# A change to a kernel

A Trainium2 kernel in Tile for eight cores. Each change is traced through the code before it is run; then its result is given, and at the end why.

## The inputs

From the reference program:

~~~python
kernel_name = 'mk_macaron_d1_jaxref_r4_0318c1'
_drawn_inputs = setup_float32
def setup_float32(seed: int=0):
    np.random.seed(seed)
    _w = jnp.asarray
    def _L0_attn_setup():
        import jax, jax.numpy as jnp
        import numpy as np
        NUM_HEADS = 16
        ROPE_BASE = 10000.0
        QK_GAIN_INIT = 12.0
        EPS = 1e-06
        ROPE_MASK = jnp.asarray(np.tile([1.0, 0.0], NUM_HEADS // 2), dtype=jnp.float32)
        def _rope_cos_sin(seqlen, head_dim, dtype):
            half = head_dim // 2
            inv_freq = ROPE_BASE ** (-jnp.arange(0, half, dtype=jnp.float32) / half)
            theta = jnp.arange(seqlen, dtype=jnp.float32)[:, None] * inv_freq[None, :]
            return (jnp.cos(theta).astype(dtype), jnp.sin(theta).astype(dtype))
        def _apply_rope(t, cos, sin):
            d2 = t.shape[-1] // 2
            t1, t2 = (t[..., :d2], t[..., d2:])
            c = cos[None, :, None, :]
            s = sin[None, :, None, :]
            return jnp.concatenate([t1 * c - t2 * s, t1 * s + t2 * c], axis=-1)
        def _unit_norm(t):
            return t * jax.lax.rsqrt(jnp.sum(t * t, axis=-1, keepdims=True) + EPS)
        key = jax.random.key(0)
        k0, k1, k2 = jax.random.split(key, 3)
        B, S, Dm = (2, 512, 512)
        x = jax.random.normal(k0, (B, S, Dm), dtype=jnp.float32)
        w_qkv = jax.random.normal(k1, (Dm, 3 * Dm), dtype=jnp.float32) * Dm ** (-0.5)
        w_out = jax.random.normal(k2, (Dm, Dm), dtype=jnp.float32) * Dm ** (-0.5)
        q_gain = jnp.full((NUM_HEADS,), QK_GAIN_INIT, dtype=jnp.float32)
        return {'x': x, 'w_qkv': w_qkv, 'w_out': w_out, 'q_gain': q_gain}
    _L0_attn_in = _L0_attn_setup()
    def _L0_ffn_setup():
        import jax, jax.numpy as jnp
        import numpy as np
        DIM_IN = 512
        DIM_HIDDEN = 2048
        key = jax.random.key(0)
        k_x, k_g, k_u, k_d = jax.random.split(key, 4)
        s_in = 1.0 / np.sqrt(DIM_IN)
        s_hid = 1.0 / np.sqrt(DIM_HIDDEN)
        x = jax.random.normal(k_x, (4, 512, DIM_IN), dtype=jnp.float32)
        w_gate = jax.random.uniform(k_g, (DIM_HIDDEN, DIM_IN), jnp.float32, -s_in, s_in)
        w_up = jax.random.uniform(k_u, (DIM_HIDDEN, DIM_IN), jnp.float32, -s_in, s_in)
        w_down = jax.random.uniform(k_d, (DIM_IN, DIM_HIDDEN), jnp.float32, -s_hid, s_hid)
        return {'x': x, 'w_gate': w_gate, 'w_up': w_up, 'w_down': w_down}
    _L0_ffn_in = _L0_ffn_setup()
    _d = {'L0_attn_x': _L0_attn_in['x'], 'L0_attn_w_qkv': _L0_attn_in['w_qkv'], 'L0_attn_w_out': _L0_attn_in['w_out'], 'L0_attn_q_gain': _L0_attn_in['q_gain'], 'L0_ffn_w_gate': _L0_ffn_in['w_gate'], 'L0_ffn_w_up': _L0_ffn_in['w_up'], 'L0_ffn_w_down': _L0_ffn_in['w_down']}
    _x0 = _d['L0_attn_x']
    _d['L0_attn_x'] = jax.random.normal(jax.random.fold_in(jax.random.key(0), 1), (8, 512, 512), dtype=_x0.dtype)
    del _x0
    return _d
def setup_float32(seed=0):
    import zlib
    import numpy as np
    out = dict(_drawn_inputs(seed))
    spreads = {'L0_attn_q_gain': (12.0, 0.2)}
    factors = {}
    for name, (base, spread) in spreads.items():
        noise = np.random.default_rng([zlib.crc32(name.encode()), seed]).standard_normal(out[name].shape)
        drawn = base * np.exp(spread * noise) if base else spread * noise
        out[name] = jnp.asarray(drawn.astype(out[name].dtype))
    for name, factor in factors.items():
        out[name] = (out[name] * factor).astype(out[name].dtype)
    return out
def setup_inputs():
    return {k: jnp.asarray(v).astype(jnp.bfloat16) for k, v in setup_float32(0).items()}
~~~

## The kernel

This version passes the check below.

~~~python
import numpy as np
import ml_dtypes
import concourse.bass as bass
from concourse import mybir
BF = mybir.dt.bfloat16
F32 = mybir.dt.float32
I32 = mybir.dt.int32
ACT = mybir.ActivationFunctionType
ALU = mybir.AluOpType
AX = mybir.AxisListType
NH, D, S, DM, DH = 16, 32, 512, 512, 2048
def input_shard_spec():
    return {"L0_attn_x": (("core_a", "core_b", "hbm"), None, None)}
def _tables():
    half = D // 2
    inv = (10000.0 ** (-np.arange(half, dtype=np.float32) / np.float32(half))).astype(np.float32)
    th = np.arange(S, dtype=np.float32)[:, None] * inv[None, :]
    c, s = np.cos(th), np.sin(th)
    tab = np.concatenate([c, c, -s, s], axis=1).astype(np.float32)
    tab = tab.reshape(4, 128, 64).transpose(1, 0, 2)
    return np.ascontiguousarray(tab.astype(ml_dtypes.bfloat16))
def kernel(tc, ins, outs):
    nc = tc.nc
    out = outs[0]
    x = ins["L0_attn_x"]
    v, act, pe, gp = nc.vector, nc.scalar, nc.tensor, nc.gpsimd
    ident_d = nc.inline_tensor(np.eye(128, dtype=np.float32).astype(ml_dtypes.bfloat16))
    rope_d = nc.inline_tensor(_tables())
    with tc.sbuf_pool(name="const", bufs=1) as cp, tc.sbuf_pool(name="work", bufs=2) as wp, \
         tc.psum_pool(name="pffn", bufs=3) as pffn, tc.psum_pool(name="pst", bufs=1) as pst, \
         tc.psum_pool(name="pmm", bufs=3) as pmm:
        xs = cp.tile([128, 4, DM], BF, name="xs")
        for hf in range(2):
            nc.sync.dma_start(out=xs[:, 2 * hf:2 * hf + 2, :],
                              in_=x[0, 256 * hf:256 * hf + 256, :].rearrange("(t p) d -> p t d", p=128))
        ident = cp.tile([128, 128], BF, name="ident")
        nc.scalar.dma_start(out=ident[:], in_=ident_d[:, :])
        rope = cp.tile([128, 4, 64], BF, name="rope")
        nc.scalar.dma_start(out=rope[:], in_=rope_d[:, :, :])
        gain = cp.tile([128, NH], BF, name="gain")
        nc.scalar.dma_start(out=gain[:], in_=ins["L0_attn_q_gain"][None, :].to_broadcast([128, NH]))
        wg = [cp.tile([128, 4, 512], BF, name=f"wg{c}") for c in range(4)]
        wu = [cp.tile([128, 4, 512], BF, name=f"wu{c}") for c in range(4)]
        for c in range(4):
            for w, src in ((wg, "L0_ffn_w_gate"), (wu, "L0_ffn_w_up")):
                nc.sync.dma_start_transpose(out=w[c][:], in_=ins[src][512 * c:512 * c + 512, :])
        wd = [cp.tile([128, 4, 512], BF, name=f"wd{c}") for c in range(4)]
        for c in range(4):
            nc.sync.dma_start_transpose(out=wd[c][:], in_=ins["L0_ffn_w_down"][:, 512 * c:512 * c + 512])
        wqkv = cp.tile([128, 4, 3 * DM], BF, name="wqkv")
        nc.sync.dma_start(out=wqkv[:], in_=ins["L0_attn_w_qkv"].rearrange("(k p) n -> p k n", p=128))
        wo = cp.tile([128, 4, DM], BF, name="wo")
        nc.sync.dma_start(out=wo[:], in_=ins["L0_attn_w_out"].rearrange("(k p) n -> p k n", p=128))
        vaug = cp.tile([128, 4, NH, 33], BF, name="vaug")
        gp.memset(vaug[:], 1.0)
        qT = cp.tile([128, 4, S], BF, name="qT")
        kT = cp.tile([128, 4, S], BF, name="kT")
        x1 = cp.tile([128, 4, DM], F32, name="x1")
        x2 = cp.tile([128, 4, DM], F32, name="x2")
        mine = [cp.tile([128, DM], BF, name=f"mine{b}") for b in range(4)]
        every = [cp.tile([128, 8, DM], BF, name=f"every{b}") for b in range(4)]
        nhalf = cp.tile([128, 1], F32, name="nhalf")
        gp.memset(nhalf[:], -0.5)
        def ln(src, b, nm):
            st = wp.tile([128, 6], F32, name="st")
            mv = wp.tile([128, 2], F32, name="mv")
            rs = wp.tile([128, 1], F32, name="rs")
            v.bn_stats(st[:], src[:, b, :])
            v.bn_aggr(mv[:], st[:])
            gp.tensor_scalar(rs[:], mv[:, 1:2], 1e-5, 1.0, op0=ALU.add, op1=ALU.mult)
            gp.tensor_tensor(rs[:], rs[:], nhalf[:], ALU.pow)
            xn = wp.tile([128, DM], BF, name="xn")
            v.tensor_scalar(xn[:], src[:, b, :], mv[:, 0:1], rs[:], op0=ALU.subtract, op1=ALU.mult)
            yield
            ps = pmm.tile([128, 4, 128], BF, name="tp", tag="mm")
            for k in range(4):
                pe.transpose(ps[:, k, :], xn[:, 128 * k:128 * k + 128], ident[:])
            act.copy(nm, ps[:])
            yield
        def ffn(xnT, blocks, silu, store):
            n = 128 * len(blocks)
            m = 512 // n
            gT = wp.tile([128, 16, n], BF, name=f"gT{n}")
            for j in range(16 // m):
                pg = pffn.tile([128, m, n], F32, name="pg", tag="f")
                pu = pffn.tile([128, m, n], F32, name="pu", tag="f")
                for w, p in ((wg, pg), (wu, pu)):
                    for i in range(m):
                        hb = m * j + i
                        for k in range(4):
                            pe.matmul(p[:, i, :], w[hb // 4][:, k, 128 * (hb % 4):128 * (hb % 4) + 128], xnT[:, k, :],
                                      start=k == 0, stop=k == 3)
                    if w is wg:
                        yield
                sg = wp.tile([128, m, n], BF, name="sg")
                if silu:
                    act.activation(sg[:], pg[:], ACT.Silu)
                    v.tensor_tensor(gT[:, m * j:m * j + m, :], sg[:], pu[:], ALU.mult)
                else:
                    act.activation(sg[:], pg[:], ACT.Tanh, scale=0.5)
                    sh = wp.tile([128, m, n], BF, name="sh")
                    v.scalar_tensor_tensor(sh[:], sg[:], 1.0, pg[:], op0=ALU.add, op1=ALU.mult)
                    v.tensor_tensor(gT[:, m * j:m * j + m, :], sh[:], pu[:], ALU.mult)
                yield
            for i, b in enumerate(blocks):
                pd = pffn.tile([128, DM], F32, name="pd", tag="f")
                for hb in range(16):
                    pe.matmul(pd[:], gT[:, hb, 128 * i:128 * i + 128], wd[hb // 4][:, hb % 4, :],
                              start=hb == 0, stop=hb == 15)
                    if hb % 4 == 3 and hb != 15:
                        yield
                store(b, pd, 0.5 if silu else 0.25)
                yield
        def store1(b, pd, sc):
            v.scalar_tensor_tensor(x1[:, b, :], pd[:], sc, xs[:, b, :], op0=ALU.mult, op1=ALU.add)
        def store2(b, pd, sc):
            v.scalar_tensor_tensor(mine[b][:], pd[:], sc, x2[:, b, :], op0=ALU.mult, op1=ALU.add)
        def qkv(b):
            xnT = wp.tile([128, 4, 128], BF, name="xnTa")
            yield from ln(x1, b, xnT[:])
            pqk = []
            for c in range(3):
                p = pmm.tile([128, DM], F32, name="pq", tag="mm")
                for k in range(4):
                    pe.matmul(p[:], xnT[:, k, :], wqkv[:, k, 512 * c:512 * c + 512], start=k == 0, stop=k == 3)
                pqk.append(p)
            sq = wp.tile([128, 2, DM], F32, name="sq")
            for c in range(2):
                act.activation(sq[:, c, :], pqk[c][:], ACT.Square)
            ss = wp.tile([128, 32], F32, name="ss")
            v.tensor_reduce(ss[:], sq[:].rearrange("p c (h d) -> p (c h) d", d=D), axis=AX.X, op=ALU.add)
            act.copy(vaug[:, b, :, 0:32], pqk[2][:].rearrange("p (h d) -> p h d", h=NH))
            yield
            xe = wp.tile([128, 32], F32, name="xe")
            y = wp.tile([128, 32], F32, name="y")
            w = wp.tile([128, 32], F32, name="w")
            v.tensor_scalar(xe[:], ss[:], 1e-6, None, op0=ALU.add)
            v.tensor_scalar(y[:].bitcast(I32), xe[:].bitcast(I32), -0.5, 1597463007.0, op0=ALU.mult, op1=ALU.add)
            for _ in range(2):
                gp.tensor_tensor(w[:], y[:], y[:], ALU.mult)
                gp.tensor_tensor(w[:], w[:], xe[:], ALU.mult)
                gp.tensor_scalar(w[:], w[:], -0.5, 1.5, op0=ALU.mult, op1=ALU.add)
                gp.tensor_tensor(y[:], y[:], w[:], ALU.mult)
            gp.tensor_tensor(y[:, 0:16], y[:, 0:16], gain[:], ALU.mult)
            qk = wp.tile([128, 32, D], BF, name="qk")
            for c in range(2):
                v.tensor_tensor(qk[:, 16 * c:16 * c + 16, :], pqk[c][:].rearrange("p (h d) -> p h d", h=NH),
                                y[:, 16 * c:16 * c + 16].unsqueeze(2).to_broadcast([128, 16, D]), ALU.mult)
            yield
            ev = qk[:].rearrange("p (e o) d -> p e o d", o=2)[:, :, 0, :]
            ra = wp.tile([128, 16, D], BF, name="ra")
            rb = wp.tile([128, 16, D], BF, name="rb")
            cc = rope[:, b, 0:32].unsqueeze(1).to_broadcast([128, 16, 32])
            s1 = rope[:, b, 32:48].unsqueeze(1).to_broadcast([128, 16, 16])
            s2 = rope[:, b, 48:64].unsqueeze(1).to_broadcast([128, 16, 16])
            gp.tensor_tensor(rb[:, :, 0:16], ev[:, :, 16:32], s1, ALU.mult)
            v.tensor_tensor(rb[:, :, 16:32], ev[:, :, 0:16], s2, ALU.mult)
            v.tensor_tensor(ra[:], ev, cc, ALU.mult)
            v.tensor_tensor(ev, ra[:], rb[:], ALU.add)
            yield
            pt = pmm.tile([128, 8, 128], BF, name="pt", tag="mm")
            for g in range(8):
                pe.transpose(pt[:, g, :], qk[:, 4 * g:4 * g + 4, :].rearrange("p h d -> p (h d)"), ident[:])
            yield
            v.tensor_copy(qT[:, :, 128 * b:128 * b + 128], pt[:, 0:4, :])
            act.copy(kT[:, :, 128 * b:128 * b + 128], pt[:, 4:8, :])
            yield
        def attn(b):
            ng = 4 // (b + 1)
            w = 128 * (b + 1)
            yn = wp.tile([128, DM], BF, name="yn")
            py, last = [None, None], [None, None]
            def pv(gs, rp, pT):
                for gi, g in enumerate(gs):
                    for hh in range(2):
                        h = 4 * g + 2 * rp + hh
                        hg = h // 8
                        if py[hg] is None:
                            py[hg] = pmm.tile([128, 8, 33], F32, name="py", tag="mm")
                        for t in range(b + 1):
                            c0 = gi * w + 128 * t
                            m = pe.matmul(py[hg][:, h - 8 * hg, :], pT[:, hh, c0:c0 + 128], vaug[:, t, h, :],
                                          start=t == 0, stop=t == b)
                            if last[hg] is not None:
                                tc.add_manual_dep(m.ins, last[hg].ins.name, mybir.DependencyInfo(
                                    mybir.DependencyClass.NoSync, mybir.DependencyReason.DATA), reason="bank order")
                            last[hg] = m
                            done[hg] += 1
                for hg in range(2):
                    if done[hg] == 8 * (b + 1):
                        done[hg] = 0
                        rc = wp.tile([128, 8], F32, name="rc")
                        v.reciprocal(rc[:], py[hg][:, :, 32])
                        v.tensor_tensor(yn[:, 256 * hg:256 * hg + 256].rearrange("p (h d) -> p h d", d=D),
                                        py[hg][:, :, 0:32], rc[:].unsqueeze(2).to_broadcast([128, 8, D]), ALU.mult)
            done = [0, 0]
            gsets = [list(range(g0, min(g0 + ng, 4))) for g0 in range(0, 4, ng)]
            prev = None
            for gs in gsets:
                for rp in range(2):
                    st = pst.tile([128, 2, 512], F32, name="st")
                    pT = wp.tile([128, 2, 512], BF, name="pT", bufs=4)
                    for gi, g in enumerate(gs):
                        for t in range(b + 1):
                            for hh in range(2):
                                r = 64 * rp + 32 * hh
                                c0 = gi * w + 128 * t
                                pe.matmul(st[:, hh, c0:c0 + 128], kT[r:r + 32, g, 128 * t:128 * t + 128],
                                          qT[r:r + 32, g, 128 * b:128 * b + 128], start=True, stop=True)
                    nn = len(gs) * w
                    act.activation(pT[:, :, 0:nn], st[:, :, 0:nn], ACT.Exp)
                    dg = pT[:, :, 0:nn].rearrange("p h (g c) -> p h g c", c=w)[:, :, :, 128 * b:128 * b + 128]
                    gp.affine_select(out=dg, in_=dg, pattern=[[0, 2], [0, len(gs)], [1, 128]],
                                     compare_op=ALU.is_ge, fill=0.0, base=0, channel_multiplier=-1)
                    yield
                    if prev is not None:
                        pv(*prev)
                        yield
                    prev = (gs, rp, pT)
            pv(*prev)
            yield
            pt = pmm.tile([128, 4, 128], BF, name="pty", tag="mm")
            for g in range(4):
                pe.transpose(pt[:, g, :], yn[:, 128 * g:128 * g + 128], ident[:])
            yT = wp.tile([128, 4, 128], BF, name="yT")
            act.copy(yT[:], pt[:])
            yield
            po = pmm.tile([128, DM], F32, name="po", tag="mm")
            for k in range(4):
                pe.matmul(po[:], yT[:, k, :], wo[:, k, :], start=k == 0, stop=k == 3)
            v.tensor_tensor(x2[:, b, :], po[:], x1[:, b, :], ALU.add)
            yield
        def run(g):
            for _ in g:
                pass
        xf = [cp.tile([128, 4, 128], BF, name=f"xf{b}") for b in range(4)]
        def main(b):
            yield from qkv(b)
            yield from attn(b)
            yield from ln(x2, b, xf[b][:])
        def weave(m, nm, f, nf):
            fi = 0
            for mi in range(1000):
                with tc.high_priority(2000):
                    if next(m, "end") == "end":
                        break
                while fi < (mi + 1) * nf // nm:
                    if next(f, "end") == "end":
                        break
                    fi += 1
            run(f)
        xA = cp.tile([128, 4, 256], BF, name="xA")
        xB = [cp.tile([128, 4, 128], BF, name=f"xB{i}") for i in range(2)]
        for b in range(2):
            run(ln(xs, b, xA[:, :, 128 * b:128 * b + 128]))
        run(ffn(xA, [0, 1], True, store1))
        for b in range(2):
            run(ln(xs, 2 + b, xB[b][:]))
        weave(main(0), 13, ffn(xB[0], [2], False, store1), 12)
        weave(main(1), 17, ffn(xB[1], [3], False, store1), 12)
        with tc.collective(replica_groups=[list(range(8))], shared_outs=[e[:] for e in every], sems=4) as cc:
            def store2g(b, pd, sc):
                store2(b, pd, sc)
                cc.remote_dma_broadcast_einops(every[b][:], mine[b][:], remote_sem=cc.sems[b], repeat="R p f -> S p R f")
            weave(main(2), 25, ffn(xf[0], [0], False, store2g), 12)
            weave(main(3), 25, ffn(xf[1], [1], False, store2g), 12)
            run(ffn(xf[2], [2], False, store2g))
            run(ffn(xf[3], [3], True, store2g))
            for b in range(4):
                cc.wait_inc(cc.sems[b], 16, acquire=[every[b][:]])
                nc.sync.dma_start(out=out[:, 128 * b:128 * b + 128, :].rearrange("r p f -> p r f"), in_=every[b][:])
~~~

## The check

Each version is built for the chip and then run in the instruction-level simulator with its race detector on. The run must end, and the outputs must be finite and agree with the reference within bounds. A version can fail by a data race, a semaphore race, a deadlock, NaN or inf, wrong values, a read of memory that it has not written, or a refusal by the build. The simulator fills memory that was never written with NaN and refuses most reads of bytes that still belong to an earlier tile. Tile gives a tile its slot at its first write; tiles of one tag take their slots in the order in which the code first writes them, while other ready work may be reordered; a deadlock over slots is found when the kernel is built.

## Change 1, to the kernel above

~~~diff
--- before.py
+++ after.py
@@ -28,7 +28,7 @@
     rope_d = nc.inline_tensor(_tables())
     with tc.sbuf_pool(name="const", bufs=1) as cp, tc.sbuf_pool(name="work", bufs=2) as wp, \
          tc.psum_pool(name="pffn", bufs=3) as pffn, tc.psum_pool(name="pst", bufs=1) as pst, \
-         tc.psum_pool(name="pmm", bufs=3) as pmm:
+         tc.psum_pool(name="pmm", bufs=2) as pmm, tc.psum_pool(name="pat", bufs=1) as pat:
         xs = cp.tile([128, 4, DM], BF, name="xs")
         for hf in range(2):
             nc.sync.dma_start(out=xs[:, 2 * hf:2 * hf + 2, :],
@@ -61,7 +61,7 @@
         every = [cp.tile([128, 8, DM], BF, name=f"every{b}") for b in range(4)]
         nhalf = cp.tile([128, 1], F32, name="nhalf")
         gp.memset(nhalf[:], -0.5)
-        def ln(src, b, nm):
+        def ln(src, b, nm, pool=None):
             st = wp.tile([128, 6], F32, name="st")
             mv = wp.tile([128, 2], F32, name="mv")
             rs = wp.tile([128, 1], F32, name="rs")
@@ -72,7 +72,7 @@
             xn = wp.tile([128, DM], BF, name="xn")
             v.tensor_scalar(xn[:], src[:, b, :], mv[:, 0:1], rs[:], op0=ALU.subtract, op1=ALU.mult)
             yield
-            ps = pmm.tile([128, 4, 128], BF, name="tp", tag="mm")
+            ps = (pool or pmm).tile([128, 4, 128], BF, name="tp", tag="mm")
             for k in range(4):
                 pe.transpose(ps[:, k, :], xn[:, 128 * k:128 * k + 128], ident[:])
             act.copy(nm, ps[:])
@@ -119,17 +119,19 @@
             xnT = wp.tile([128, 4, 128], BF, name="xnTa")
             yield from ln(x1, b, xnT[:])
             pqk = []
-            for c in range(3):
+            for c in (2, 0, 1):
                 p = pmm.tile([128, DM], F32, name="pq", tag="mm")
                 for k in range(4):
                     pe.matmul(p[:], xnT[:, k, :], wqkv[:, k, 512 * c:512 * c + 512], start=k == 0, stop=k == 3)
                 pqk.append(p)
+                if c == 2:
+                    act.copy(vaug[:, b, :, 0:32], p[:].rearrange("p (h d) -> p h d", h=NH))
+            pqk = pqk[1:]
             sq = wp.tile([128, 2, DM], F32, name="sq")
             for c in range(2):
                 act.activation(sq[:, c, :], pqk[c][:], ACT.Square)
             ss = wp.tile([128, 32], F32, name="ss")
             v.tensor_reduce(ss[:], sq[:].rearrange("p c (h d) -> p (c h) d", d=D), axis=AX.X, op=ALU.add)
-            act.copy(vaug[:, b, :, 0:32], pqk[2][:].rearrange("p (h d) -> p h d", h=NH))
             yield
             xe = wp.tile([128, 32], F32, name="xe")
             y = wp.tile([128, 32], F32, name="y")
@@ -176,7 +178,7 @@
                         h = 4 * g + 2 * rp + hh
                         hg = h // 8
                         if py[hg] is None:
-                            py[hg] = pmm.tile([128, 8, 33], F32, name="py", tag="mm")
+                            py[hg] = pat.tile([128, 8, 33], F32, name="py", tag="mm")
                         for t in range(b + 1):
                             c0 = gi * w + 128 * t
                             m = pe.matmul(py[hg][:, h - 8 * hg, :], pT[:, hh, c0:c0 + 128], vaug[:, t, h, :],
@@ -219,13 +221,13 @@
                     prev = (gs, rp, pT)
             pv(*prev)
             yield
-            pt = pmm.tile([128, 4, 128], BF, name="pty", tag="mm")
+            pt = pat.tile([128, 4, 128], BF, name="pty", tag="mm")
             for g in range(4):
                 pe.transpose(pt[:, g, :], yn[:, 128 * g:128 * g + 128], ident[:])
             yT = wp.tile([128, 4, 128], BF, name="yT")
             act.copy(yT[:], pt[:])
             yield
-            po = pmm.tile([128, DM], F32, name="po", tag="mm")
+            po = pat.tile([128, DM], F32, name="po", tag="mm")
             for k in range(4):
                 pe.matmul(po[:], yT[:, k, :], wo[:, k, :], start=k == 0, stop=k == 3)
             v.tensor_tensor(x2[:, b, :], po[:], x1[:, b, :], ALU.add)
@@ -234,14 +236,21 @@
             for _ in g:
                 pass
         xf = [cp.tile([128, 4, 128], BF, name=f"xf{b}") for b in range(4)]
-        def main(b):
-            yield from qkv(b)
+        def tail(b):
             yield from attn(b)
-            yield from ln(x2, b, xf[b][:])
+            yield from ln(x2, b, xf[b][:], pat)
+        def both(*gs):
+            gs = list(gs)
+            while gs:
+                for g in list(gs):
+                    if next(g, "end") == "end":
+                        gs.remove(g)
+                    else:
+                        yield
         def weave(m, nm, f, nf):
             fi = 0
             for mi in range(1000):
-                with tc.high_priority(2000):
+                with tc.high_priority(4000):
                     if next(m, "end") == "end":
                         break
                 while fi < (mi + 1) * nf // nm:
@@ -256,14 +265,14 @@
         run(ffn(xA, [0, 1], True, store1))
         for b in range(2):
             run(ln(xs, 2 + b, xB[b][:]))
-        weave(main(0), 13, ffn(xB[0], [2], False, store1), 12)
-        weave(main(1), 17, ffn(xB[1], [3], False, store1), 12)
+        weave(both(qkv(0), qkv(1), tail(0)), 22, ffn(xB[0], [2], False, store1), 12)
+        weave(both(tail(1), qkv(2)), 21, ffn(xB[1], [3], False, store1), 12)
         with tc.collective(replica_groups=[list(range(8))], shared_outs=[e[:] for e in every], sems=4) as cc:
             def store2g(b, pd, sc):
                 store2(b, pd, sc)
                 cc.remote_dma_broadcast_einops(every[b][:], mine[b][:], remote_sem=cc.sems[b], repeat="R p f -> S p R f")
-            weave(main(2), 25, ffn(xf[0], [0], False, store2g), 12)
-            weave(main(3), 25, ffn(xf[1], [1], False, store2g), 12)
+            weave(both(tail(2), qkv(3)), 28, ffn(xf[0], [0], False, store2g), 12)
+            weave(tail(3), 21, ffn(xf[1], [1], False, store2g), 12)
             run(ffn(xf[2], [2], False, store2g))
             run(ffn(xf[3], [3], True, store2g))
             for b in range(4):
~~~

### Trace

1. Hunks in order.
- Pools: `pmm` goes from 3 slots to 2, and a new PSUM pool `pat` has 1 slot.
- `ln`: new argument `pool`, and `tp` is taken from `pool or pmm`.
- `qkv`: chunks run in the order 2, 0, 1, the `vaug` copy moves up behind chunk 2, and `pqk = pqk[1:]`.
- `attn`: `py`, `pty` and `po` move to `pat`, tag `mm`.
- `main` is replaced by `tail` (attn plus ln), and `both` interleaves generators.
- `weave`: the priority goes from 2000 to 4000.
- The calls: `both(qkv(0), qkv(1), tail(0))`, `both(tail(1), qkv(2))`, `both(tail(2), qkv(3))`, `tail(3)`.

2. PSUM space. `pffn` has 3 slots of one 2 KiB bank. `pst` holds `[128, 2, 512]` F32, which is 4 KiB or 2 banks. `pmm` has 2 slots of one bank: `pt` is 8*128*2 = 2048 bytes and `pq` is 512*4 = 2048. `pat` has one slot: `po` is 2048 bytes and `py` is 8*33*4 = 1056. The sum is 3+2+2+1 = 8 banks, and the Trainium skill gives 8 banks per partition, so it fits exactly.

3. `ln` with `pool`. `(pool or pmm).tile(...)` yields the same shape and tag; `tail` passes `pat`. PE writes it and ScalarE reads it, both allowed on PSUM. This holds unless a pool object counts as false, which the printed lines do not suggest.

4. `qkv` order. The list after the loop is [p2, p0, p1], and `pqk[1:]` is [p0, p1]. `sq` and `qk` use `pqk[c]` for c in 0, 1, so q and k keep their chunks. The V chunk is copied from `p` while c == 2, which binds the right tile at that moment. The values are unchanged.

5. Can `pmm` with 2 slots block inside `qkv`? With qkv(0) and qkv(1) interleaved the first writes are tp0, tp1, then p2, p0, p1 of block 0, then p2, p0, p1 of block 1, then pt0, pt1. The `vaug` copy frees p2 without needing another `mm` tile, so p0 and p1 fit in the two slots. They free when `qk` of block 0 is written, which needs `y`, `ss` and `gain` but no PSUM slot. Block 1 then goes the same way, and pt0 follows. There is no cycle here.

6. `pat` with one slot and two `py` tiles. For b = 0, ng = 4 and gs = [0,1,2,3]. `pv` for rp = 0 touches heads 0,1,4,5 (hg 0) and then 8,9,12,13 (hg 1). So `py[1]` is first written while `py[0]` still lacks heads 2,3,6,7, which come with rp = 1. Does this deadlock? Those rp = 1 matmuls into `py[0]` need only `pT` of rp = 1, which has its own slot (`bufs=4`), and `vaug`. The manual dependency chains only matmuls of the same `hg`. Other ready work may be reordered past the blocked first write of `py[1]`, so `py[0]` can finish, be normalised and be released. For b = 1 the sets are [0,1] and [2,3], so hg 0 completes before hg 1 begins; for b = 2 and 3 each set is one group, in order. A block at b = 0 is possible only if the order is kept rigid, so this stays a minor risk.

7. The order that `both` makes. The list is `[qkv(0), qkv(1), tail(0)]`, and each pass calls `next` once on each generator, yielding after each:
~~~
for g in list(gs):
    if next(g, "end") == "end":
~~~
Nothing holds `tail(0)` back until `qkv(0)` has ended. Pass 1: qkv(0) runs to the first `yield` of `ln` (statistics and `xn`), qkv(1) does the same, and then `tail(0)` runs its first section.

8. What does that first section of `attn(0)` read? At rp = 0 it issues
`pe.matmul(st[:, hh, c0:c0 + 128], kT[r:r + 32, g, 128 * t:128 * t + 128], qT[r:r + 32, g, 128 * b:128 * b + 128], ...)`
with b = 0, t = 0, so it reads columns 0:128 of `kT` and `qT` for g = 0..3 on partitions 0..63.

9. Who writes those bytes before it? The only writers are `v.tensor_copy(qT[...], pt[:, 0:4, :])` and `act.copy(kT[...], pt[:, 4:8, :])` in `qkv`. Counting sections of qkv(0): `ln` yields twice, then come the yields after `ss`, `qk`, the rope add and the transposes, which makes six. The copies stand in the seventh section, so they run in pass 7. There is no memset of `qT` or `kT` (only `vaug` and `nhalf` have one), and no earlier phase runs `qkv`. The first read is therefore in pass 1, six passes ahead of the first write.

10. Could dependency tracking repair that? The dependencies come from access history in the order of the code. A read coded before the write becomes a write-after-read edge: the later copy is held behind the matmul, and the matmul has no producer to wait for. The priority of 4000 does not change this. `qT` and `kT` are single tiles that get their place at the first write, so at this read they hold nothing of their own.

11. `vaug` in the same interleaving. `pv` of `tail(0)` first runs in its third section (after st rp 0 and st rp 1). In pass 3 qkv(0) stands earlier in the list and its third section writes `vaug[:, 0, :, 0:32]`. That read is covered, and column 32 by the memset.

12. Later weaves. `both(tail(1), qkv(2))`: qkv(0) and qkv(1) ended in the first weave, so `qT` and `kT` for columns 0:256 have been coded. qkv(2) reads `x1[:, 2, :]`, stored by the first weave's `ffn`, which `run(f)` completes. `both(tail(2), qkv(3))` and `tail(3)` are ordered likewise. `xf[0]` is written in the first weave before `ffn(xf[0])`. The new counts 22, 21, 28 and 21 only pace the FFN sections; `run(f)` finishes what remains.

13. Weighing. The read of `kT` and `qT` columns 0:128 by attn(0) before any write is certain on every schedule, since the code itself sets the order. The `py` slot pressure in `pat` is only a possible deadlock. NaN would be the consequence if the read were let through. The forecast is a failure by a read of never-written memory.

Verdict before the run: it reads memory that it has not written, or goes out of bounds (chance of passing: 3 in 100).

### Result

The version read memory that it had not written, or went out of bounds.

~~~text
concourse.bass_interp.WorkerFailure: Worker process crashed during simulation: 1 (exit code 1), 2 (exit code 1), 3 (exit code 1), 4 (exit code 1), 5 (exit code 1), 6 (exit code 1), 7 (exit code 1), 8 (exit code 1)
Worker 1 raised RuntimeError: Attempt to read data for sbuf tensor kT_154 (id: 26) accessed memory that's uninitialized
(The other workers' errors are in this exception's `raised`, and on stderr.)
~~~

## Trying a fix

Steps 7 to 9 found this fault: `tail(0)` in the first `both` reads `kT` before `qkv(0)` writes it. The message names `kT_154` (id 26) as uninitialized on worker 1. The repair must run `tail(0)` after `qkv(0)`; the later weaves already have finished producers.

~~~diff
--- before.py
+++ after.py
@@ -237,4 +237,7 @@
                 pass
         xf = [cp.tile([128, 4, 128], BF, name=f"xf{b}") for b in range(4)]
+        def main(b):
+            yield from qkv(b)
+            yield from tail(b)
         def tail(b):
             yield from attn(b)
@@ -266,5 +269,5 @@
         for b in range(2):
             run(ln(xs, 2 + b, xB[b][:]))
-        weave(both(qkv(0), qkv(1), tail(0)), 22, ffn(xB[0], [2], False, store1), 12)
+        weave(both(main(0), qkv(1)), 22, ffn(xB[0], [2], False, store1), 12)
         weave(both(tail(1), qkv(2)), 21, ffn(xB[1], [3], False, store1), 12)
         with tc.collective(replica_groups=[list(range(8))], shared_outs=[e[:] for e in every], sems=4) as cc:
~~~

`qkv(0)` codes its `kT`, `qT` and `vaug` writes in seven sections before the eight of `tail(0)`; with seven of `qkv(1)` the count stays 22. PSUM stays at 8 banks. The main risk is the one `pat` slot, where `py[1]` waits for `py[0]`; the later matmuls into `py[0]` can pass it, and the failing version built with that structure. Wrong values hidden behind the first fault look unlikely. Chance of passing: 90 in 100.

The patched version passed the check.

The run confirms that `qkv(0)` ahead of `tail(0)` closes the read of unwritten memory, and that the single `pat` slot with two `py` tiles neither blocks nor gives wrong values; the patched version was not run on a chip. The patch cures the fault. It gives up taking turns in code between `tail(0)` and `qkv(1)`, whose seven sections are now all emitted before `tail(0)` starts. The later weaves need no mending.

## Why change 1 failed

Dependency tracking follows the order in which instructions are emitted: a read emitted first has no producer, and the later copy is ordered only after it. In the first kernel, `yield from qkv(b)` before `yield from attn(b)` in `main` protected the reads of both `qT` and `kT`. A chip would be harmed too by the code: block 0's scores would be formed from whatever bytes SBUF held. Not run.

The trace in hindsight. Steps 7 to 9 decided it, and step 10 says why dependency tracking could not help; they hold.

Step 6 left one doubt, two `py` tiles at b = 0 on the single `pat` slot. The failing version was built and reached simulation, and the patched version keeps those lines and passes, so that is no deadlock there. The patched version also keeps the interleaving of `qkv(0)` with `qkv(1)` from step 5 on two `pmm` slots, and its run went to the end.

To carry over. When generators that emit instructions are changed from running one after another to running in turns, count the yields of the producer up to its write and of the consumer up to its first read; a read emitted before a write does not wait for that write. If both fall in the same pass, the order of the generators in the list decides.
